# A change to a kernel

A Trainium2 kernel in raw Bass. Each change is traced through the code before it is run; then its result is given, and at the end why.

## The inputs

The reference program's inputs, by name, type and shape:

~~~text
x: float32 [32, 128, 128]
ctx_1024: float32 [32, 128, 128]
L0_xattn_Wq: float32 [128, 128]
L0_xattn_Wk: float32 [128, 128]
L0_xattn_Wv: float32 [128, 128]
L0_xattn_Wo: float32 [128, 128]
L0_ffn_norm_weight: float32 [128]
L0_ffn_router_w: float32 [8, 128]
L0_ffn_sw1: float32 [128, 512]
L0_ffn_sb1: float32 [512]
L0_ffn_sw2: float32 [512, 128]
L0_ffn_sb2: float32 [128]
L0_ffn_ew1: float32 [8, 128, 512]
L0_ffn_eb1: float32 [8, 512]
L0_ffn_ew2: float32 [8, 512, 128]
L0_ffn_eb2: float32 [8, 128]
L1_xattn_w_q: float32 [128, 128]
L1_xattn_w_k: float32 [128, 128]
L1_xattn_w_v: float32 [128, 128]
L1_xattn_w_o: float32 [128, 128]
L1_ffn_Wg: float32 [8, 128]
L1_ffn_ln_scale: float32 [8, 128]
L1_ffn_ln_bias: float32 [8, 128]
L1_ffn_W1: float32 [8, 128, 32]
L1_ffn_b1: float32 [8, 32]
L1_ffn_W2: float32 [8, 32, 128]
L1_ffn_b2: float32 [8, 128]
~~~

## The kernel

This version passes the check below. Parts that the changes do not touch are left out, as marked.

~~~python
from contextlib import ExitStack
import numpy as np
import concourse.bass as bass
from concourse import mybir
P = 128
B = 32
H, D = 16, 8
BLK = 8
GB = 4
G = B // GB
GT = GB * P
E0, HID = 8, 512
NE = E0 + 1
# ... lines 14 to 20 stand in the diff
EARLY_STATS = 22
V_COLS = 2 * (D + 1)
V_HALF = BLK * V_COLS + D + 1
Q_TERMS = (0, 0, 0, 1, 1, 2)
K_TERMS = (0, 1, 2, 0, 1, 0)
TILE = P // 2
SCORE_ROWS = TILE - 2
STACKS = 2 * len(Q_TERMS)
MAX_ROWS = 2 * 2 * BLK
CHUNK = 4
# ... lines 31 to 36 left out
CHUNKS_OUT = 2
# ... lines 38 to 46 left out
def wait(eng, sem, value):
    if not (isinstance(value, int) and value <= 0):
        eng.wait_ge(sem, value)
# ... lines 50 to 56 left out
class Kernel:
    def __init__(self, nc, ins, out):
        self.nc, self.ins, self.out = nc, ins, out
        self.ctx = ExitStack()
        self.open_sems = []
    def sb(self, name, shape, dtype=F32):
        return self.ctx.enter_context(self.nc.sbuf_tensor(name, shape, dtype))
# ... lines 64 to 70 left out
    def sems(self, prefix, names):
        return {n: self.sem(f"{prefix}_{n}") for n in names.split()}
# ... lines 73 to 83 left out
            self.temp = self.sb("temp", [P, 8, GT])
            self.attn_w = self.sb("attn_w", [P, 6, P])
            self.rope_t = self.sb("rope_t", [P, 2, P])
            self.ident = self.sb("ident", [P, P])
            self.ident16 = self.sb("ident16", [P, P], BF16)
            self.q_stack = self.sb("q_stack", [P, SLOTS, BLK * GT], BF16)
            self.k_stack = self.sb("k_stack", [P, SLOTS, BLK * GT], BF16)
            self.one_rows = self.sb("one_rows", [P, 2], BF16)
            self.nmT = self.sb("nmT", [MAX_ROWS, 2, P], BF16)
# ... lines 93 to 99 left out
            self.half = self.sb("half", [P, 8])
# ... lines 101 to 113 left out
    def consts(self):
# ... lines 115 to 117 left out
        pair = self.sb("one_pair", [P, 2])
        with nc.Block() as block:
            @block.gpsimd
            def _(pool):
# ... lines 122 to 129 left out
                nc.gpsimd.tensor_tensor(pair[:], self.ident[:, SCORE_ROWS:TILE], self.ident[:, TILE + SCORE_ROWS:P],
                                        ALU.add).then_inc(done, 1)
                pool.wait_ge(done, 6)
                nc.gpsimd.tensor_tensor(self.one_rows[:], pair[:, 0:1].to_broadcast([P, 2]),
                                        pair[:, 1:2].to_broadcast([P, 2]), ALU.add).then_inc(done, 1)
                nc.gpsimd.memset(self.half[:], -0.5).then_inc(done, 1)
# ... lines 136 to 143 left out
    def half_statistics(self, dve, u):
        nc, e = self.nc, self.early
        wait(dve, e["mv"], u - 1)
        for j in range(2):
            last = nc.vector.bn_stats(self.fbn[:, u % 2, j], self.x[:, 2 * u + j])
        last.then_inc(e["stats"], 1)
        dve.wait_ge(e["stats"], u + 1)
        for j in range(2):
            last = nc.vector.bn_aggr(self.fmv[:, 2 * u + j], self.fbn[:, u % 2, j])
        last.then_inc(e["mv"], 1)
    def inverse_scales(self, pool, n):
        nc, e = self.nc, self.early
        first, end = SCALES_AT[n], SCALES_AT[n + 1]
        pool.wait_ge(e["mv"], end // 2)
        nc.gpsimd.tensor_scalar(self.fveps[:, first:end], self.fmv[:, first:end, 1], 1.0 + EPS_RMS, EPS_LN * EPS_RMS,
                                ALU.mult, ALU.add).then_inc(e["veps"], 1)
        pool.wait_ge(e["veps"], n + 1)
        nc.gpsimd.tensor_tensor(self.fscale[:, first:end], self.fveps[:, first:end],
                                self.half[:, 0:1].to_broadcast([P, end - first]), ALU.pow).then_inc(e["scale"], 1)
    def attention(self, l):
        nc, ps = self.nc, self.psum
        rope = l == 0
        s = self.sems(f"a{l}", """w_in stats mv veps rstd xn xn_tr c_tr xT cT mm_q mm_k v_mm
            t1_q t2_q rot_q t1_k t2_k rot_k high_q high_k rest_q rest_k mid_q mid_k low_q low_k v_out
            zeroed p1 negmax nm_zero split_high split nm_tr nm_out
            p2 exps v_zero v_st pv u_out u_tr den y y_tr yT o_mm x_add routed0 routed""")
        x_in = [self.sem(f"a{l}_x_in{g}") for g in range(G)]
        c_in = [self.sem(f"a{l}_c_in{r}") for r in range(2)]
        stacked = [self.sem(f"a{l}_stacked{r}") for r in range(SLOTS)]
        gathered = [self.sem(f"a{l}_gathered{r}") for r in range(YG)]
        nm_sent = [self.sem(f"a{l}_nm_sent{r}") for r in range(2)]
# ... lines 175 to 182 stand in the diff
        with ExitStack() as local:
            def sb(name, shape, dtype=F32):
                return local.enter_context(nc.sbuf_tensor(f"a{l}_{name}", shape, dtype))
            v_all = sb("v", [P, B, P])
            parts = [sb(f"{n}_parts", [P, 2, 3, GT], BF16) for n in "qk"]
            q_stack, k_stack, nmT = self.q_stack, self.k_stack, self.nmT
            bn = sb("bn", [P, 2, GB, 6])
            mv = sb("mv", [P, 2, GB, 2])
            veps = sb("veps", [P, 2, GB])
            rstd = sb("rstd", [P, 2, GB])
            negmax = sb("negmax", [P, 2, 2, BLK])
            nm_cols = sb("nm_cols", [P, 2, P], BF16)
            nm_parts = nm_cols[:, :, 0:MAX_ROWS].rearrange("p r (a n b) -> p r a n b", a=2, n=2)
# ... lines 196 to 205 stand in the diff
            rest = [sb(f"rest_{n}", [P, GT]) for n in "qk"]
            if l == 1:
                self.ffn1_buffers(sb)
            w_q, w_qs, w_k, w_ks, w_v, w_o = (self.attn_w[:, n] for n in range(6))
            weights = ((w_q, w_qs), (w_k, w_ks))
            cos4 = self.rope_t[:, 0:1].to_broadcast([P, GB, P])
            sin4 = self.rope_t[:, 1:2].to_broadcast([P, GB, P])
# ... lines 213 to 221 stand in the diff
            def four(ap):
                return ap.rearrange("p (b t) -> p b t", b=GB)
            def at(t, offset, first=0):
                g, j = (t - offset) // GB + 2, (t - offset) % GB
# ... lines 226 to 231 stand in the diff
                @block.sync
                def _(sp):
                    def load_c(g):
                        wait(sp, s["c_tr"], g - 1)
                        sp.dma_start(four(self.c_in[:, g % 2]), self.ins["ctx"][:, bass.ts(g, GB)],
                                     ).then_inc(c_in[g % 2], 16)
                    if l == 0:
                        sp.dma_start(self.x[:, 0:GB], self.ins["x"][:, 0:GB]).then_inc(x_in[0], 16)
                    load_c(0)
                    sp.dma_start(self.attn_w[:], self.ins[f"attn_w{l}"]).then_inc(s["w_in"], 16)
                    if rope:
                        sp.dma_start(self.rope_t[:], self.ins["rope"]).then_inc(s["w_in"], 16)
                    load_c(1)
                    if l == 1:
                        self.ffn1_load(sp)
                    if l == 0:
                        for g in range(1, G):
                            sp.dma_start(self.x[:, bass.ts(g, GB)], self.ins["x"][:, bass.ts(g, GB)],
                                         ).then_inc(x_in[g], 16)
                    def stack(g, w, part):
                        slot = g % SLOTS
                        sp.wait_ge(s[("high_", "mid_", "low_")[part] + qk[w]], g + 1)
                        if part == 0 and w == 1:
                            if l == 0:
                                sp.wait_ge(cleared[slot], 2)
                            wait(sp, s["p2"], 2 * GB * (g - SLOTS + 1))
                        for t in range(len(Q_TERMS)):
                            if (Q_TERMS, K_TERMS)[w][t] != part:
# ... lines 260 to 271 stand in the diff
                def _(pool):
                    nc.gpsimd.memset(nm_cols[:], 0.0).then_inc(s["nm_zero"], 1)
                    nc.gpsimd.memset(v_st[:], 0.0).then_inc(s["v_zero"], 1)
                    pool.wait_ge(s["v_zero"], 1)
                    pool.wait_ge(s["nm_zero"], 1)
                    for r in range(2):
                        nc.gpsimd.memset(v_heads[:, r, :, :, D:D + 1], 1.0).then_inc(s["v_st"], 1)
# ... lines 279 to 284 left out
                    def inverse_std(g):
                        pool.wait_ge(s["mv"], GB * (g + 1))
                        nc.gpsimd.tensor_scalar(veps[:, g % 2], mv[:, g % 2, :, 1], EPS_LN, None, ALU.add).then_inc(s["veps"], 1)
                        pool.wait_ge(s["veps"], g + 1)
                        wait(pool, s["xn"], 2 * (g - 1))
                        nc.gpsimd.tensor_tensor(rstd[:, g % 2], veps[:, g % 2], self.half[:, 0:GB], ALU.pow).then_inc(s["rstd"], 1)
                    def rotate(w, g):
                        n = qk[w]
                        pool.wait_ge(s["t1_" + n], g + 1)
                        pool.wait_ge(s["t2_" + n], g + 1)
                        nc.gpsimd.tensor_tensor(rot[w][:], rot[w][:], t2[w][:], ALU.add).then_inc(s["rot_" + n], 1)
                    def remainder(w, g):
# ... lines 297 to 306 left out
                    def values(b):
                        pool.wait_ge(s["v_out"], b // GB + 1)
                        if b == 0:
                            pool.wait_ge(s["v_st"], 2)
                        wait(pool, s["pv"], 2 * (b - 1))
                        nc.gpsimd.tensor_copy(v_heads[:, b % 2, :, :, 0:D],
                                              v_all[:, b].rearrange("p (n m d) -> p n m d", n=2, d=D),
                                              ).then_inc(s["v_st"], 1)
                    def split(b):
# ... lines 316 to 318 left out
                        nc.gpsimd.tensor_copy(nm_parts[:, r, :, 0], negmax[:, r]).then_inc(s["split_high"], 1)
                        pool.wait_ge(s["split_high"], b + 1)
                        nc.gpsimd.tensor_tensor(nm_parts[:, r, :, 1], negmax[:, r], nm_parts[:, r, :, 0],
# ... lines 322 to 332 stand in the diff
                                rotate(w, g)
                            g = at(t, offset + HIGH_AT)
                            if rope and g is not None:
                                remainder(w, g)
# ... lines 337 to 343 stand in the diff
                            gather(t + GATHER)
                        if l == 1 and t == 0:
# ... lines 346 to 352 left out
                def _(act):
                    def copy_c(g):
                        act.wait_ge(s["c_tr"], g + 1)
                        wait(act, s["v_mm"], g - 1)
                        wait(act, s["mm_k"], (2 if rope else 1) * (g - 1))
                        nc.scalar.activation(self.cT[:, g % 2], ps[:, B_BANK], ACT.Copy).then_inc(s["cT"], 1)
                    def copy_x(g):
                        act.wait_ge(s["xn_tr"], g + 1)
                        wait(act, s["mm_q"], (2 if rope else 1) * (g - 1))
                        nc.scalar.activation(self.xT[:, g % 2], ps[:, B_BANK], ACT.Copy).then_inc(s["xT"], 1)
                    def copy_v(g):
                        act.wait_ge(s["v_mm"], g + 1)
                        nc.scalar.activation(v_all[:, bass.ts(g, GB)], four(ps[:, B_BANK]), ACT.Copy).then_inc(s["v_out"], 1)
                    def high(w, g):
                        n = qk[w]
                        act.wait_ge(s[("rot_" if rope else "mm_") + n], g + 1)
                        if g >= 2:
                            slot, turns = ring(g - 2)
                            act.wait_ge(stacked[slot], 16 * STACKS * turns)
                        nc.scalar.activation(parts[w][:, g % 2, 0], rot[w][:] if rope else ps[:, A_BANK],
                                             ACT.Copy).then_inc(s["high_" + n], 1)
                    def middle(w, g):
                        n = qk[w]
                        act.wait_ge(s["rest_" + n], g + 1)
                        nc.scalar.activation(parts[w][:, g % 2, 1], rest[w][:], ACT.Copy).then_inc(s["mid_" + n], 1)
                    def exp(b, half):
                        act.wait_ge(s["p2"], 2 * b + half + 1)
                        wait(act, s["pv"], 2 * (b - 2) + half + 1)
                        nc.scalar.activation(pt[:, b % 2, half].rearrange("p a b t -> p a (b t)"),
# ... lines 382 to 415 stand in the diff
                            g = at(t, offset + HIGH_AT)
                            if g is not None:
                                high(w, g)
# ... lines 419 to 436 stand in the diff
                            act.dma_start(rows[:, bass.ts(t // GB, n)], self.zeros[:].unsqueeze(1).to_broadcast([P, n, P]),
                                          ).then_inc(self.cleared_rows, 16)
                        if l == 1 and t == 4:
                            self.ffn1_weights_act(act)
                    if l == 1:
                        self.ffn1_act(act, B_BANK, A_BANK, P1_BANK, PV_BANK)
                @block.vector
                def _(dve):
                    def routed(b):
                        dve.wait_ge(gathered[b % YG], 32 * ((b - HALF) // YG + 1))
                        nc.vector.scalar_tensor_tensor(self.x[:, b], yg[:, b % YG, 0], self.gates[:, b, 0:1],
                                                       self.x[:, b], ALU.mult, ALU.add).then_inc(s["routed0"], 1)
                    def routed_second(b):
                        dve.wait_ge(s["routed0"], b - HALF + 1)
                        nc.vector.scalar_tensor_tensor(self.x[:, b], yg[:, b % YG, 1], self.gates[:, b, 1:2],
                                                       self.x[:, b], ALU.mult, ALU.add).then_inc(s["routed"], 1)
                    def statistics(g, j):
# ... lines 454 to 460 left out
                        nc.vector.bn_stats(bn[:, g % 2, j], self.x[:, b]).then_inc(s["stats"], 1)
                        dve.wait_ge(s["stats"], b + 1)
                        wait(dve, s["rstd"], g - 1)
                        wait(dve, s["xn"], 2 * (g - 1))
                        nc.vector.bn_aggr(mv[:, g % 2, j], bn[:, g % 2, j]).then_inc(s["mv"], 1)
                    def norm(g, half):
                        dve.wait_ge(s["mv"], GB * (g + 1))
                        dve.wait_ge(s["rstd"], g + 1)
                        wait(dve, s["xn_tr"], g)
                        for j in (2 * half, 2 * half + 1):
                            last = nc.vector.tensor_scalar(self.xn[:, j * P:(j + 1) * P], self.x[:, GB * g + j],
                                                           mv[:, g % 2, j, 0:1], rstd[:, g % 2, j:j + 1], ALU.subtract, ALU.mult)
                        last.then_inc(s["xn"], 1)
                    def rotate(w, g):
                        n = qk[w]
                        dve.wait_ge(s["mm_" + n], 2 * g + 1)
                        wait(dve, s["high_" + n], g)
                        wait(dve, s["rest_" + n], g)
                        nc.vector.tensor_tensor(four(rot[w][:]), four(ps[:, A_BANK]), cos4, ALU.mult,
                                                ).then_inc(s["t1_" + n], 1)
                    def rotate_swapped(w, g):
                        n = qk[w]
                        dve.wait_ge(s["mm_" + n], 2 * g + 2)
                        wait(dve, s["rot_" + n], g)
                        nc.vector.tensor_tensor(four(t2[w][:]), four(ps[:, A_BANK]), sin4, ALU.mult,
                                                ).then_inc(s["t2_" + n], 1)
                    def remainder(w, g):
# ... lines 488 to 492 left out
                    def maxima(b, unit):
                        bank = p1_bank(b, unit)
                        dve.wait_ge(s["p1"], 2 * b + unit + 1)
                        if unit == 0:
                            wait(dve, s["split"], b - 1)
# ... lines 498 to 513 stand in the diff
                        for slot in (0, 2):
                            nc.vector.tensor_copy(k_stack[:, slot].bitcast(F32), one_word).then_inc(cleared[slot], 1)
                    if rope:
# ... lines 517 to 550 stand in the diff
                            self.ffn1_weights_dve(dve, TAIL_BANK)
                        if l == 1 and t >= B:
# ... lines 553 to 556 left out
                    if l == 1:
                        first_statistics(2)
                        self.ffn1_dve(dve, s["x_add"], A_BANK, P2_BANK, TAIL_BANK)
                @block.tensor
                def _(pe):
                    def a_free(t):
                        for w, offset in ((1, K_AT), (0, Q_AT)):
                            g = at(t, offset)
                            if g is not None:
                                pe.wait_ge(s[("t1_" if rope else "rest_") + qk[w]], g + 1)
# ... lines 567 to 574 left out
                    def transpose_c(g):
                        pe.wait_ge(c_in[g % 2], 16 * (g // 2 + 1))
                        self.transpose_in(pe, B_BANK, self.c_in[:, g % 2]).then_inc(s["c_tr"], 1)
                    def transpose_x(g):
                        pe.wait_ge(s["xn"], 2 * g + 2)
                        self.transpose_in(pe, B_BANK, self.xn).then_inc(s["xn_tr"], 1)
# ... lines 581 to 593 left out
                    def p1(b, unit):
                        if b == LATE and unit == 1:
                            pe.wait_ge(s["t2_q" if rope else "rest_q"], G)
                            pe.wait_ge(s["xT"], G)
# ... lines 598 to 600 left out
                        else:
                            wait(pe, s["negmax"], 2 * b + (unit if b < LATE else 0))
# ... lines 603 to 611 left out
                    def p2(b, half):
                        pe.wait_ge(nm_sent[b % 2], 32 * (b // 2 + 1))
                        wait(pe, s["exps"], 2 * b + half)
                        for j in range(4):
                            for par in range(2):
                                blk = 4 * half + j
                                last = nc.tensor.matmul(ps[:, P2_BANK + par, bass.ts(j, P)],
                                                        cols(k_stack, b, blk, par, TILE),
                                                        cols(q_stack, b, blk, par, TILE),
                                                        start=True, stop=True, tile_position=(TILE * par, 0))
                        last.then_inc(s["p2"], 1)
                    def pv(b, half):
# ... lines 624 to 630 stand in the diff
                                c0 = (V_HALF - D - 1) * par + V_COLS * (4 * half + j)
                                last = nc.tensor.matmul(ps[32 * j:32 * j + V_COLS, PV_BANK, bass.ts(half, P)],
                                                        v_st[:, b % 2, c0:c0 + V_COLS], pt[:, b % 2, half, par, j],
                                                        start=par == 0, stop=par == 1, tile_position=(0, 32 * j))
# ... lines 635 to 659 stand in the diff
                            for n in range(WARM):
                                nc.tensor.matmul(ps[:, TAIL_BANK, bass.ts(n % GB, P)], self.ident16[:], self.ident16[:],
# ... lines 662 to 678 stand in the diff
                                if g is not None:
# ... lines 680 to 704 stand in the diff
        nc, ps = self.nc, self.psum
        s = self.sems("f0", """small_in b2_src bias_in sel tri iota b_hi b_rest b_mid b_low rows_zero
            b2_in sw_in w_in xn xn_tr xT logit_mm prob
            top eq rank best m0 left m1 mask total rtot prefix scan small pos slot block_of
# ... lines 709 to 711 left out
        stored = [self.sem(f"f0_stored{r}") for r in range(CHUNKS_OUT)]
# ... lines 713 to 718 left out
        xn = self.x_norm
        with ExitStack() as local:
            def sb(name, shape, dtype=F32):
                return local.enter_context(nc.sbuf_tensor(f"f0_{name}", shape, dtype))
# ... lines 723 to 732 left out
            mv, scale = self.fmv, self.fscale
# ... lines 734 to 749 left out
            pos = self.temp[:, 3, 0:E0 * HALF]
            small = sb("small", [P, 10, E0])
            slotf = sb("slotf", [P, B, 2])
            after = sb("after", [1, HSLOT, E0 - 1], BF16)
# ... lines 754 to 756 left out
            w2 = sb("w2", [P, NE, HID])
            xT = sb("xT", [P, G, GT])
# ... lines 759 to 765 stand in the diff
            yg = xT[:].rearrange("p (n g) (j d) -> p n (g j) d", n=2, d=P)
            tiles = [slice(HALF * i, HALF * (i + 1)) for i in range(2)]
            with nc.Block() as block:
                @block.sync
                def _(sp):
                    for dst, name in ((rw[:], "f0_rw"), (nw[:], "f0_nw")):
                        sp.dma_start(dst, self.ins[name]).then_inc(s["small_in"], 16)
                    sp.dma_start(b2_src[:], self.ins["f0_b2"][SH:NE]).then_inc(s["b2_src"], 16)
                    sp.dma_start(w1[:, SH, 0:HID], self.ins["f0_w1"][:, SH]).then_inc(s["sw_in"], 16)
                    sp.dma_start(w2[:, SH], self.ins["f0_w2"][:, SH]).then_inc(s["sw_in"], 16)
                    sp.dma_start(w1[:, :, HID:HID + HB], self.ins["f0_b1"].rearrange("p (e h) -> p e h", e=NE),
                                 ).then_inc(s["bias_in"], 16)
                    sp.wait_ge(s["b_low"], 1)
                    sp.wait_ge(s["rows_zero"], 1)
                    for part in range(3):
                        sp.dma_start(b2_shared[part:part + 1], b_parts[:, part]).then_inc(s["b2_in"], 16)
                    for e in range(E0):
                        sp.dma_start(w1[:, e, 0:HID], self.ins["f0_w1"][:, e]).then_inc(s["w_in"], 16)
                        sp.dma_start(w2[:, e], self.ins["f0_w2"][:, e]).then_inc(s["w_in"], 16)
                    sp.dma_start(b2_all[:], self.ins["f0_b2"][0:E0].unsqueeze(0).to_broadcast([P, E0, P]),
                                 ).then_inc(s["w_in"], 16)
                    def load(c):
                        first, end = chunk_blocks(c)
                        r = c % CHUNKS_IN * CHUNK
                        sp.dma_start(chunks[:, r:r + end - first], xs_rows[:, first:end]).then_inc(chunk_in[c % CHUNKS_IN], 16)
                    for c in range(NCHUNK):
                        if c % HCHUNK == 0:
                            sp.wait_ge(self.scattered[c // HCHUNK], 16 * 2 * HALF)
# ... lines 794 to 903 left out
                def _(dve):
                    def norm(g):
                        dve.wait_ge(self.early["mv"], 2 * (g + 1))
                        dve.wait_ge(self.early["scale"], 1 if g < 4 else 2 if g < 7 else 3)
                        for j in range(GB):
                            b = GB * g + j
                            last = nc.vector.tensor_scalar(xn[:, b], self.x[:, b], mv[:, b, 0:1], scale[:, b:b + 1],
                                                           ALU.subtract, ALU.mult)
                        last.then_inc(s["xn"], 1)
# ... lines 913 to 1007 left out
                        nc.vector.tensor_copy(self.slots[:, tiles[p]], slotf[:, tiles[p]]).then_inc(s["slot"], 1)
# ... lines 1009 to 1051 left out
                    def block_weights(k):
                        slot = slot_of(k)
# ... lines 1054 to 1093 left out
                def _(pe):
# ... lines 1095 to 1173 left out
                    def block_transpose(k):
                        slot = slot_of(k)
# ... lines 1176 to 1186 left out
                    def block_up(k):
                        slot = slot_of(k)
# ... lines 1189 to 1243 left out
        f.mv = sb("f1_mv", [P, 2, GB, 2])
        f.veps = sb("f1_veps", [P, 2, GB])
        f.rstd = sb("f1_rstd", [P, 2, GB])
        f.xh = sb("f1_xh", [P, 2, GT])
        f.xT = sb("f1_xT", [P, 2, GT])
# ... lines 1249 to 1278 left out
        nc, ps, f = self.nc, self.psum, self.f1
# ... lines 1280 to 1293 left out
        nc, ps, f = self.nc, self.psum, self.f1
# ... lines 1295 to 1304 left out
        for part in range(3):
# ... lines 1306 to 1317 left out
        nc, ps, f = self.nc, self.psum, self.f1
# ... lines 1319 to 1347 left out
    def ffn1_norms(self, dve, x_add):
# ... lines 1349 to 1360 left out
        def norm(g):
            dve.wait_ge(f.s["mv"], g + 1)
            dve.wait_ge(f.s["rstd"], g + 1)
            wait(dve, f.s["xh_tr"], g - 1)
            for j in range(GB):
                last = nc.vector.tensor_scalar(f.xh[:, g % 2, bass.ts(j, P)], self.x[:, GB * g + j],
                                               f.mv[:, g % 2, j, 0:1], f.rstd[:, g % 2, j:j + 1], ALU.subtract, ALU.mult)
            last.then_inc(f.s["xh"], 1)
        return statistics, norm
    def ffn1_dve(self, dve, x_add, GATE_BANK, SPREAD_BANK, BACK_BANK):
        nc, ps, f = self.nc, self.psum, self.f1
        statistics, norm = self.ffn1_norms(dve, x_add)
# ... lines 1373 to 1396 left out
        def add_x(g):
            dve.wait_ge(f.s["back"], g + 1)
            nc.vector.tensor_tensor(self.x[:, bass.ts(g, GB)], ps[:, BACK_BANK].rearrange("p (j n) -> p j n", j=GB),
                                    self.x[:, bass.ts(g, GB)], ALU.add).then_inc(f.s["out"], 1)
# ... lines 1401 to 1413 left out
        nc, ps, f = self.nc, self.psum, self.f1
# ... lines 1415 to 1497 left out
def kernel(**inputs):
# ... lines 1499 to 1531 left out
    ins = {n: nc.dram_tensor(f"in_{n}", v.shape, mybir.dt.from_np(v.dtype), kind="ExternalInput").ap()
# ... lines 1533 to 1535 left out
    got = run_bass_kernel_spmd(nc, [{f"in_{n}": v for n, v in arrays.items()}], core_ids=[0]).results[0]["out"]
    return np.ascontiguousarray(got.transpose(1, 0, 2))
~~~

## The check

Each version is built for the chip and then run in the instruction-level simulator with its race detector on. The run must end, and the outputs must be finite and agree with the reference within bounds. A version can fail by a data race, a semaphore race, a deadlock, NaN or inf, wrong values, a read of memory that it has not written, or a refusal by the build. The simulator fills memory that was never written with NaN and refuses most reads of bytes that still belong to an earlier tile.

## Change 1, to the kernel above

~~~diff
--- before.py
+++ after.py
@@ -14,7 +14,7 @@
 HB = HID // P
 E1, H1 = 8, 32
 NB1 = E1 * H1 // P
-SLOTS = 3
+SLOTS = 4
 YG = 8
 WARM = 10
 SCALES_AT = (0, 16, 28, 32)
@@ -175,8 +175,8 @@
         cleared = [self.sem(f"a{l}_cleared{r}") for r in range(SLOTS)] if l == 0 else None
         C_AT, V_AT, K_AT, Q_AT, X_AT = (-4, -1, -2, 0, -2) if rope else (-4, -1, -2, 4, 2)
         STAT_AT, NORM_AT = (-9, -4) if rope else (-6, -1)
-        HIGH_AT = 3 if rope else 1
-        MID_AT = 4 if rope else 2
+        HIGH_AT = 3 if rope else 0
+        MID_AT = 4 if rope else 1
         LATE = 22 if rope else 26
         GATHER = 20
         FIRST = -17
@@ -196,10 +196,10 @@
             v_st = sb("v_st", [P, 2, 2 * V_HALF])
             v_par = v_st[:].rearrange("p r (n x) -> p r n x", n=2)[:, :, :, 0:BLK * V_COLS]
             v_heads = v_par.rearrange("p r n (m c) -> p r n m c", c=V_COLS)
-            u = sb("u", [P, 2, P])
-            rden = sb("rden", [P, BLK, 2])
-            y = sb("y", [P, P])
-            yT = sb("yT", [P, P])
+            u = sb("u", [P, 2, 2, P])
+            rden = sb("rden", [P, 2 * BLK, 2])
+            y = sb("y", [P, 2, 2, P // 2])
+            yT = sb("yT", [P, 2, P])
             yg = sb("yg", [P, YG, 2, P]) if l == 1 else None
             t2 = [sb(f"t2_{n}", [P, GT]) for n in "qk"] if rope else None
             rot = [sb(f"rot_{n}", [P, GT]) for n in "qk"] if rope else None
@@ -213,9 +213,8 @@
             pt = self.temp[:].rearrange("p (r h a) (b t) -> p r h a b t", r=2, h=2, b=4)
             P1_BANK, P2_BANK, A_BANK, B_BANK, PV_BANK, TAIL_BANK = 0, 2, 4, 5, 6, 7
             nm_psum = ps[:, PV_BANK].bitcast(BF16)[:, 4 * P:5 * P]
-            sums = ps[:, TAIL_BANK, 0:2 * P].rearrange("p (m c) -> p m c", c=32)[:, :, 0:V_COLS].rearrange(
-                "p m (n d) -> p m n d", n=2)
-            y_heads = y[:].rearrange("p (n m d) -> p m n d", n=2, m=BLK)
+            sums = ps[:, TAIL_BANK].rearrange("p (m c) -> p m c", c=32)[:, :, 0:V_COLS].rearrange("p m (n d) -> p m n d", n=2)
+            y_heads = y[:].rearrange("p n i (m d) -> p (i m) n d", m=BLK)
             zero_word = self.zero[:].to_broadcast([P, BLK * GT // 2])
             one_word = self.one_rows[:].bitcast(F32).to_broadcast([P, BLK * GT // 2])
             qk = "qk"
@@ -226,6 +225,9 @@
                 return g if j == first and 0 <= g < G else None
             def p1_bank(b, unit):
                 return A_BANK if b >= LATE and unit == 1 else P1_BANK
+            def pair(t, offset):
+                k = (t - offset) // 2
+                return k if (t - offset) % 2 == 0 and 0 <= k < B // 2 else None
             def ring(g):
                 return g % SLOTS, g // SLOTS + 1
             with nc.Block() as block:
@@ -260,12 +262,28 @@
                                 continue
                             sp.dma_start((q_stack, k_stack)[w][t:P:BLK, slot], parts[w][:, g % 2, part],
                                          ).then_inc(stacked[slot], 16)
-                    for g in range(G):
-                        if g + 2 < G:
+                    def send_nm(b):
+                        r = b % 2
+                        sp.wait_ge(s["nm_out"], b + 1)
+                        wait(sp, s["p2"], 2 * (b - SLOTS * GB) + 2)
+                        for n in range(2):
+                            rows = q_stack[SCORE_ROWS + n:P:TILE, b // GB % SLOTS].rearrange(
+                                "p (b j t) -> p b j t", b=BLK, j=GB)[:, :, b % GB]
+                            sp.dma_start(rows, nmT[2 * BLK * n:2 * BLK * (n + 1), r]).then_inc(nm_sent[r], 16)
+                    for t in range(FIRST, B + 2):
+                        g = at(t, C_AT + 1)
+                        if g is not None and g + 2 < G:
                             load_c(g + 2)
-                        for w in (1, 0):
-                            for part in range(3):
-                                stack(g, w, part)
+                        for w, offset in ((1, K_AT), (0, Q_AT)):
+                            g = at(t, offset + HIGH_AT)
+                            if g is not None:
+                                stack(g, w, 0)
+                            g = at(t, offset + MID_AT)
+                            if g is not None:
+                                stack(g, w, 1)
+                                stack(g, w, 2)
+                        if 0 <= t - 1 < B:
+                            send_nm(t - 1)
                     if l == 1:
                         self.ffn1_store(sp)
                 @block.gpsimd
@@ -322,11 +340,11 @@
                                                 ALU.subtract).then_inc(s["split"], 1)
                     if l == 0:
                         nc.gpsimd.memset(q_stack[:, 2].bitcast(F32), 0.0).then_inc(cleared[2], 1)
-                    for t in range(FIRST, B + 2):
+                    for t in range(FIRST, B + 3):
                         if 0 <= t - 1 < B:
                             split(t - 1)
-                        if 0 <= t - 2 < B:
-                            values(t - 2)
+                        if 0 <= t - 3 < B:
+                            values(t - 3)
                         for w, offset in ((1, K_AT), (0, Q_AT)):
                             g = at(t, offset + 2)
                             if rope and g is not None:
@@ -337,7 +355,7 @@
                             g = at(t, offset + MID_AT)
                             if g is not None:
                                 low(w, g)
-                        g = at(t, STAT_AT + 3)
+                        g = at(t, STAT_AT + 4)
                         if g is not None:
                             inverse_std(g)
                         if l == 1 and HALF <= t + GATHER < B:
@@ -382,34 +400,32 @@
                                              ps[:, P2_BANK:P2_BANK + 2], ACT.Exp, scale=SCALE).then_inc(s["exps"], 1)
                     def copy_u(b):
                         act.wait_ge(s["pv"], 2 * b + 2)
-                        wait(act, s["u_tr"], b)
-                        nc.scalar.activation(u[:].rearrange("p a t -> p (a t)"), ps[:, PV_BANK, 0:2 * P], ACT.Copy,
+                        wait(act, s["u_tr"], b // 2)
+                        nc.scalar.activation(u[:, b % 2].rearrange("p a t -> p (a t)"), ps[:, PV_BANK, 0:2 * P], ACT.Copy,
                                              ).then_inc(s["u_out"], 1)
                     def copy_nm(b):
                         r = b % 2
                         act.wait_ge(s["nm_tr"], b + 1)
                         wait(act, nm_sent[r], 32 * (b // 2))
                         nc.scalar.activation(nmT[:, r], nm_psum[0:MAX_ROWS], ACT.Copy).then_inc(s["nm_out"], 1)
-                    def send_nm(b):
-                        r = b % 2
-                        act.wait_ge(s["nm_out"], b + 1)
-                        wait(act, s["p2"], 2 * (b - SLOTS * GB) + 2)
-                        for n in range(2):
-                            rows = q_stack[SCORE_ROWS + n:P:TILE, b // GB % SLOTS].rearrange(
-                                "p (b j t) -> p b j t", b=BLK, j=GB)[:, :, b % GB]
-                            act.dma_start(rows, nmT[2 * BLK * n:2 * BLK * (n + 1), r]).then_inc(nm_sent[r], 16)
-                    def copy_yT(b):
-                        act.wait_ge(s["y_tr"], b + 1)
-                        wait(act, s["o_mm"], b)
-                        nc.scalar.activation(yT[:], ps[:, TAIL_BANK, 0:P], ACT.Copy).then_inc(s["yT"], 1)
+                    def copy_yT(k):
+                        act.wait_ge(s["y_tr"], k + 1)
+                        wait(act, s["o_mm"], k)
+                        nc.scalar.activation(yT[:].rearrange("p i t -> p (i t)"), ps[:, TAIL_BANK, 0:2 * P], ACT.Copy,
+                                             ).then_inc(s["yT"], 1)
                     if l == 0:
                         for slot in range(2):
                             nc.scalar.activation(q_stack[:, slot].bitcast(F32), zero_word, ACT.Copy,
                                                  ).then_inc(cleared[slot], 1)
                         nc.scalar.activation(k_stack[:, 1].bitcast(F32), one_word, ACT.Copy).then_inc(cleared[1], 1)
-                    for t in range(FIRST, B + 4):
+                    for t in range(FIRST, B + 6):
+                        if 0 <= t - 5 < B:
+                            copy_u(t - 5)
+                        k = pair(t, 7)
+                        if k is not None:
+                            copy_yT(k)
                         if 0 <= t - 3 < B:
-                            exp(t - 3, 1)
+                            exp(t - 3, 0)
                         if 0 <= t - 1 < B:
                             copy_nm(t - 1)
                         for w, offset in ((1, K_AT), (0, Q_AT)):
@@ -419,18 +435,12 @@
                             g = at(t, offset + MID_AT)
                             if g is not None:
                                 middle(w, g)
+                        if 0 <= t - 3 < B:
+                            exp(t - 3, 1)
                         for piece, offset in ((copy_c, C_AT), (copy_v, V_AT), (copy_x, X_AT)):
-                            g = at(t, offset + 1)
+                            g = at(t, offset)
                             if g is not None:
                                 piece(g)
-                        if 0 <= t - 1 < B:
-                            send_nm(t - 1)
-                        if 0 <= t - 2 < B:
-                            exp(t - 2, 0)
-                        if 0 <= t - 3 < B:
-                            copy_u(t - 3)
-                        if 0 <= t - 4 < B:
-                            copy_yT(t - 4)
                         n = NSLOT * GB // B
                         if l == 0 and t >= 0 and t % GB == 1 and t < B:
                             rows = self.xs[:].rearrange("(c p) d -> p c d", p=P)
@@ -498,16 +508,19 @@
                         nc.vector.tensor_reduce(negmax[:, b % 2, :, 4 * unit:4 * unit + 4],
                                                 ps[:, bank:bank + 2].rearrange("p n (b t) -> p n b t", b=4),
                                                 AX, ALU.max, negate=True).then_inc(s["negmax"], 1)
-                    def add_x(b):
-                        dve.wait_ge(s["o_mm"], b + 1)
-                        nc.vector.tensor_tensor(self.x[:, b], ps[:, TAIL_BANK, 2 * P:3 * P], self.x[:, b], ALU.add,
-                                                ).then_inc(s["x_add"], 1)
-                    def normalise(b):
-                        dve.wait_ge(s["u_tr"], b + 1)
+                    def add_x(k):
+                        dve.wait_ge(s["o_mm"], k + 1)
+                        nc.vector.tensor_tensor(self.x[:, 2 * k:2 * k + 2],
+                                                ps[:, TAIL_BANK, 2 * P:4 * P].rearrange("p (i n) -> p i n", i=2),
+                                                self.x[:, 2 * k:2 * k + 2], ALU.add).then_inc(s["x_add"], 2)
+                    def reciprocals(k):
+                        dve.wait_ge(s["u_tr"], k + 1)
                         nc.vector.reciprocal(rden[:], sums[:, :, :, D]).then_inc(s["den"], 1)
-                        dve.wait_ge(s["den"], b + 1)
-                        wait(dve, s["y_tr"], b)
-                        nc.vector.tensor_tensor(y_heads, sums[:, :, :, 0:D], rden[:].unsqueeze(3).to_broadcast([P, BLK, 2, D]),
+                    def normalise(k):
+                        dve.wait_ge(s["den"], k + 1)
+                        wait(dve, s["y_tr"], k)
+                        nc.vector.tensor_tensor(y_heads, sums[:, :, :, 0:D],
+                                                rden[:].unsqueeze(3).to_broadcast([P, 2 * BLK, 2, D]),
                                                 ALU.mult).then_inc(s["y"], 1)
                     nc.vector.memset(ps[:, PV_BANK], 0.0).then_inc(s["zeroed"], 1)
                     if l == 0:
@@ -517,34 +530,38 @@
                         dve.wait_ge(s["w_in"], 32)
                     if l == 1:
                         first_statistics, first_norm = self.ffn1_norms(dve, s["x_add"])
-                    for t in range(FIRST, B + 4):
+                    for t in range(FIRST, B + 6):
                         if 0 <= t < B:
                             maxima(t, 0)
-                        if 0 <= t - 4 < B:
-                            normalise(t - 4)
+                        k = pair(t, 6)
+                        if k is not None:
+                            reciprocals(k)
+                        for half in range(2):
+                            g = at(t, NORM_AT + half)
+                            if g is not None:
+                                norm(g, half)
+                        if k is not None:
+                            normalise(k)
+                        k = pair(t, 7)
+                        if k is not None:
+                            add_x(k)
+                        if 0 <= t < B:
+                            maxima(t, 1)
+                        for w, offset in ((1, K_AT), (0, Q_AT)):
+                            g = at(t, offset)
+                            if g is not None:
+                                (rotate if rope else remainder)(w, g)
+                            g = at(t, offset + 1)
+                            if rope and g is not None:
+                                rotate_swapped(w, g)
                         for j in range(GB):
                             g = at(t, STAT_AT + j)
                             if g is not None:
                                 statistics(g, j)
-                        for half in range(2):
-                            g = at(t, NORM_AT + half)
-                            if g is not None:
-                                norm(g, half)
-                        if 0 <= t < B:
-                            maxima(t, 1)
-                        for w, offset in ((1, K_AT), (0, Q_AT)):
-                            g = at(t, offset)
-                            if rope and g is not None:
-                                rotate(w, g)
-                            g = at(t, offset + 1)
-                            if g is not None:
-                                (rotate_swapped if rope else remainder)(w, g)
-                        if 0 <= t - 4 < B:
-                            add_x(t - 4)
                         if l == 0 and t >= EARLY_STATS:
                             u = t - EARLY_STATS
                             for unit in ((u,) if t < B else range(2 * u - 10, 2 * u - 8)):
-                                if 2 * unit + 1 <= min(t - 4, SCALES_AT[2] - 1):
+                                if 2 * unit + 1 <= min(t - 6, SCALES_AT[2] - 1):
                                     dve.wait_ge(s["x_add"], 2 * unit + 2)
                                     self.half_statistics(dve, unit)
                         if l == 1 and t == 0:
@@ -624,7 +641,7 @@
                         if half == 0:
                             pe.wait_ge(s["v_st"], b + 3)
                             wait(pe, s["u_out"], b)
-                            pe.wait_ge(s["nm_out"], min(b + 3, B))
+                            pe.wait_ge(s["nm_out"], min(b + 4, B))
                         pe.wait_ge(s["exps"], 2 * b + half + 1)
                         for par in range(2):
                             for j in range(4):
@@ -635,25 +652,31 @@
                         last.then_inc(s["pv"], 1)
                     def transpose_nm(b):
                         pe.wait_ge(s["split"], b + 1)
-                        wait(pe, s["u_out"], b - 2)
+                        wait(pe, s["u_out"], b - 3)
                         wait(pe, s["nm_out"], b)
                         nc.tensor.transpose(nm_psum, nm_cols[:, b % 2], self.ident16[:]).then_inc(s["nm_tr"], 1)
-                    def output(b):
-                        pe.wait_ge(s["yT"], b + 1)
-                        nc.tensor.matmul(ps[:, TAIL_BANK, 2 * P:3 * P], yT[:], w_o, start=True, stop=True
-                                         ).then_inc(s["o_mm"], 1)
-                    def transpose_u(b):
-                        pe.wait_ge(s["u_out"], b + 1)
-                        if l == 1 and b == 0:
+                    def output(k):
+                        pe.wait_ge(s["yT"], k + 1)
+                        for i in range(2):
+                            last = nc.tensor.matmul(ps[:, TAIL_BANK, (2 + i) * P:(3 + i) * P], yT[:, i], w_o,
+                                                    start=True, stop=True)
+                        last.then_inc(s["o_mm"], 1)
+                    def transpose_u(k):
+                        pe.wait_ge(s["u_out"], 2 * k + 2)
+                        if l == 1 and k == 0:
                             pe.wait_ge(self.f1.s["bias"], 1)
-                        wait(pe, s["x_add"], b)
-                        for n in range(2):
-                            last = nc.tensor.transpose(ps[:, TAIL_BANK, bass.ts(n, P)], u[:, n], self.ident[:])
+                        wait(pe, s["x_add"], 2 * k)
+                        for i in range(2):
+                            for n in range(2):
+                                last = nc.tensor.transpose(ps[:, TAIL_BANK, (2 * i + n) * P:(2 * i + n + 1) * P], u[:, i, n],
+                                                           self.ident[:])
                         last.then_inc(s["u_tr"], 1)
-                    def transpose_y(b):
-                        pe.wait_ge(s["y"], b + 1)
-                        nc.tensor.transpose(ps[:, TAIL_BANK, 0:P], y[:], self.ident[:]).then_inc(s["y_tr"], 1)
-                    for t in range(FIRST, B + 4):
+                    def transpose_y(k):
+                        pe.wait_ge(s["y"], k + 1)
+                        for i in range(2):
+                            last = nc.tensor.transpose(ps[:, TAIL_BANK, bass.ts(i, P)], y[:, :, i], self.ident[:])
+                        last.then_inc(s["y_tr"], 1)
+                    for t in range(FIRST, B + 6):
                         if t == -12:
                             pe.wait_ge(s["w_in"], 32 if rope else 16)
                         if t < 0:
@@ -662,17 +685,19 @@
                                                  start=True, stop=True)
                         if l == 1 and t == 0:
                             self.ffn1_weights_pe(pe, TAIL_BANK)
-                        if 0 <= t - 3 < B:
-                            p2(t - 3, 1)
                         if 0 <= t < B:
                             if t % GB == 0:
                                 slot, turns = ring(t // GB)
                                 pe.wait_ge(stacked[slot], 16 * STACKS * turns)
                             p1(t, 0)
-                        if 0 <= t - 1 < B:
-                            if t == 1:
-                                pe.wait_ge(s["zeroed"], 1)
-                            transpose_nm(t - 1)
+                        if 0 <= t - 3 < B:
+                            p2(t - 3, 0)
+                        k = pair(t, 6)
+                        if k is not None:
+                            transpose_u(k)
+                        k = pair(t, 7)
+                        if k is not None:
+                            output(k)
                         for w, offset in ((1, K_AT), (0, Q_AT)):
                             for swapped in range(2 if rope else 1):
                                 g = at(t, offset + swapped)
@@ -680,25 +705,26 @@
                                     for back in range(1, GB):
                                         a_free(t - back)
                                     product(w, g, swapped)
-                        if 0 <= t - 4 < B:
-                            transpose_u(t - 4)
+                        if 0 <= t - 1 < B:
+                            if t == 1:
+                                pe.wait_ge(s["zeroed"], 1)
+                            transpose_nm(t - 1)
                         if 0 <= t < B:
                             p1(t, 1)
-                        if 0 <= t - 2 < B:
-                            p2(t - 2, 0)
                         if 0 <= t - 3 < B:
-                            pv(t - 3, 0)
-                            pv(t - 3, 1)
-                        if 0 <= t - 4 < B:
-                            transpose_y(t - 4)
+                            p2(t - 3, 1)
                         for piece, offset in ((transpose_c, C_AT), (product_v, V_AT), (transpose_x, X_AT)):
                             g = at(t, offset)
                             if g is not None:
                                 for back in range(1, GB):
                                     b_free(t - back)
                                 piece(g)
+                        k = pair(t, 6)
+                        if k is not None:
+                            transpose_y(k)
                         if 0 <= t - 4 < B:
-                            output(t - 4)
+                            pv(t - 4, 0)
+                            pv(t - 4, 1)
                     if l == 1:
                         self.ffn1_pe(pe, s, B_BANK, A_BANK, P1_BANK, P2_BANK, PV_BANK, TAIL_BANK)
     def ffn0(self):
@@ -759,7 +785,7 @@
             h = sb("h", [P, 2, HB, GT])
             bxT = sb("bxT", [P, 2, P])
             bw = sb("bw", [P, 2, HID + HB])
-            y_out = sb("y_out", [P, CHUNKS_OUT * CHUNK, P])
+            y_out = self.temp[:, 4:6].rearrange("p a (k d) -> p (a k) d", d=P)
             chunks = xn[:, 0:CHUNKS_IN * CHUNK]
             xs_rows = self.xs[:].rearrange("(c p) d -> p c d", p=P)
             ys_rows = self.ys[:].rearrange("(c p) d -> p c d", p=P)
~~~

### Trace

1. The hunks, in diff order.
- `SLOTS = 4`: first sizes of `q_stack`, `k_stack`; lists `stacked`, `cleared`; `ring`; the p2 distances in `stack` and `send_nm`.
- `HIGH_AT`/`MID_AT` become 0/1 for layer 1.
- `u`, `rden`, `y`, `yT` hold two blocks; `sums` spans the whole TAIL_BANK; `y_heads` is reshaped.
- `pair(t, offset)` is new.
- SP: `send_nm` moves here and the stacking follows a t loop.
- Pool: loop to B+3, `values(t - 3)`, `inverse_std` at STAT_AT+4.
- ACT: `copy_u` at t-5, `copy_yT` per pair at 7, both `exp` halves at t-3, bank B copies one turn earlier.
- DVE: paired `add_x`, `reciprocals`, `normalise`; a new order of pieces; early statistics limit t-6.
- PE: `pv` at t-4, its `nm_out` wait at b+4, `transpose_nm` waiting for `u_out` b-3, paired tail pieces.
- ffn0: `y_out` becomes a view of `temp[:, 4:6]`.

2. Space. One slot is 8·512·2 = 8192 bytes, so the two stacks grow by 16384 bytes. `u` adds 1024, `y` 512, `yT` 512, `rden` 64 in attention; `y_out` gives back 8·128·4 = 4096 in ffn0. The net growth in ffn0 is 12288 bytes. Many allocations (lines 73 to 83, 93 to 99, 723 to 749) are left out, so no total against the 208 KiB can be formed. This stays an open risk.

3. Ring indices. `ring(3)` gives (3, 1) and `ring(7)` gives (3, 2). p1 at t=12 waits `stacked[3]` ≥ 16·12·1 = 192; twelve DMAs, six per operand, feed it. The count agrees once the stacking DMAs for g=3 are issued.

4. Are they issued in layer 0? `cleared` now has four semaphores. In `stack`, for part 0 and w=1, `if l == 0: sp.wait_ge(cleared[slot], 2)` is unconditional in g. The increments:
- ACT: `for slot in range(2)` on `q_stack[:, slot]` gives cleared[0] 1 and cleared[1] 1; `k_stack[:, 1]` gives cleared[1] a second.
- Pool: `q_stack[:, 2]` gives cleared[2] 1.
- DVE: `for slot in (0, 2)` on k_stack gives cleared[0] a second and cleared[2] a second.

The totals are 2, 2, 2, 0. Nothing printed increments `cleared[3]`. The old three slots already have exactly the two that the wait asks for, so no unseen increment is needed to explain the passing code.

5. When is that wait met? For K, `at(t, -2 + 3)` is g=3 when (t-1)//4+2 = 3 with remainder 0, so t=5. g=0, 1, 2 come at t=-7, -3, 1 and use slots 0, 1, 2, each reaching 2. At t=5 SP first waits `high_k` ≥ 4, then `cleared[3]` ≥ 2. The semaphore stays at 0, so SP stops there. `send_nm(4)`, later in the same turn, is never issued either.

6. Consequence on the other engines. PE's `p2(4, 0)` at t=7 waits `nm_sent[0]` ≥ 32·3 = 96. Blocks 0 and 2 gave 64, and block 4 is behind the stuck wait. PE stops in t=7 right after `p1(7, 0)`. ACT then waits for `p2`, while DVE and Pool starve. The kernel cannot end.

7. Does something race before t=7? PV_BANK: `pv(b)` waits `nm_out` ≥ b+4. At t=b+4 PE has already issued `transpose_nm(b+3)`, whose copy makes b+4, so the copy out of the bank ends before pv writes. `transpose_nm(b)` at t=b+1 waits `u_out` ≥ b-3. Pv issued so far ends at block b-4, whose `copy_u` is count b-3. The bank has been read by then, and the wait can be met.

8. Pair chain, k=0. `copy_u(0)` and `copy_u(1)` run in ACT turns 5 and 6, `transpose_u(0)` in PE turn 6 waits `u_out` ≥ 2, `reciprocals` and `normalise` follow at 6, `transpose_y(0)` waits `y` ≥ 1, and `copy_yT(0)`, `output(0)`, `add_x(0)` sit at 7. `transpose_u(1)` at t=8 waits `x_add` ≥ 2, which `add_x(0)` supplies with its increment of 2. `u[:, b % 2]` is reused after `u_tr` ≥ b//2: b=2 needs 1, the transpose of blocks 0 and 1. This closes.

9. Does the DVE read of `sums` meet PE in TAIL_BANK? `transpose_y` waits `y` ≥ k+1, after the read; `output` waits `yT`, after the ACT read; `add_x` waits `o_mm`. The bank passes between engines by completed semaphores. The PSUM page of the Trainium skill makes any two engines on one bank and quadrant at the same time a collision; none is found here. The PE transposes are fp32 and each output is taken before the next is needed.

10. `values(b)` at Pool t=b+3 waits `pv` ≥ 2(b-1), and pv(b-2) is issued in PE turn b+2. `pv(b, 0)` at t=b+4 waits `v_st` ≥ b+3: two ones-fills plus b+1 copies. Closes.

11. Could `send_nm` write a row of `q_stack` before its clearing? `nm_out` follows p1, which follows `stacked`, which follows `cleared` ≥ 2 for slots 0 to 2. Closed by `sp.wait_ge(cleared[slot], 2)`. The same line fails slot 3.

12. Early statistics: at t=33, units 12 and 13 need x up to block 27. The limit is min(27, 27), and `add_x(13)` runs at t=33 before them. Closes. The other readers of `temp[:, 4:6]` in ffn0 are left out, but ffn0 comes after the stuck block.

13. Weighing. The wait on `cleared[3]` is certain on every schedule: four slots, a threshold of 2, and no increment for index 3. It comes in layer 0 at SP turn 5, before anything in ffn0. The only thing that could precede it is a refusal for space, whose total cannot be formed. The forecast is a hang, with SP waiting for a slot that no engine clears and PE held behind it.

Verdict before the run: it deadlocks (chance of passing: 3 in 100).

### Result

The version was refused by the build.

~~~text
AssertionError: matmul: the stationary operand (lhsT) lowers to [[256, 128], [128, 2], [1, 64]], which must be a [K, M] pattern with exactly one free dimension (got 3 dims including the partition dim); slice or rearrange lhsT so its free dims merge (the compiler back end: "RHS AP can only have one free dimension")
  line 110, in build: self.attention(0)
  line 577, in attention: @block.tensor
  line 724, in _: transpose_y(k)
  line 677, in transpose_y: last = nc.tensor.transpose(ps[:, TAIL_BANK, bass.ts(i, P)], y[:, :, i], self.ident[:])
~~~

## Trying a fix

The message says that the stationary operand of a transpose has two free dimensions where one is allowed. Change 1 lays out `y` as n, i, 64 columns, so `y[:, :, i]` has two runs of 64 elements, 128 apart, in a 256-element row: `[[256, 128], [128, 2], [1, 64]]`. That order let i and m merge in `y_heads`. A repair has to make each block's 128 columns contiguous. With i outermost, i steps 128 while m covers 8·8 = 64, so they no longer merge, and `normalise` is split by block to keep three free dimensions. No other printed transpose has this slip. Step 4 also holds: `cleared[3]` gets none of its two increments, so slot 3 has to be cleared in both stacks.

~~~diff
--- before.py
+++ after.py
@@ -199,5 +199,5 @@
             u = sb("u", [P, 2, 2, P])
             rden = sb("rden", [P, 2 * BLK, 2])
-            y = sb("y", [P, 2, 2, P // 2])
+            y = sb("y", [P, 2, P])
             yT = sb("yT", [P, 2, P])
             yg = sb("yg", [P, YG, 2, P]) if l == 1 else None
@@ -215,5 +215,5 @@
             nm_psum = ps[:, PV_BANK].bitcast(BF16)[:, 4 * P:5 * P]
             sums = ps[:, TAIL_BANK].rearrange("p (m c) -> p m c", c=32)[:, :, 0:V_COLS].rearrange("p m (n d) -> p m n d", n=2)
-            y_heads = y[:].rearrange("p n i (m d) -> p (i m) n d", m=BLK)
+            y_heads = y[:].rearrange("p i (n m d) -> p i m n d", n=2, m=BLK)
             zero_word = self.zero[:].to_broadcast([P, BLK * GT // 2])
             one_word = self.one_rows[:].bitcast(F32).to_broadcast([P, BLK * GT // 2])
@@ -340,5 +340,6 @@
                                                 ALU.subtract).then_inc(s["split"], 1)
                     if l == 0:
-                        nc.gpsimd.memset(q_stack[:, 2].bitcast(F32), 0.0).then_inc(cleared[2], 1)
+                        for slot in (2, 3):
+                            nc.gpsimd.memset(q_stack[:, slot].bitcast(F32), 0.0).then_inc(cleared[slot], 1)
                     for t in range(FIRST, B + 3):
                         if 0 <= t - 1 < B:
@@ -520,10 +521,12 @@
                         dve.wait_ge(s["den"], k + 1)
                         wait(dve, s["y_tr"], k)
-                        nc.vector.tensor_tensor(y_heads, sums[:, :, :, 0:D],
-                                                rden[:].unsqueeze(3).to_broadcast([P, 2 * BLK, 2, D]),
-                                                ALU.mult).then_inc(s["y"], 1)
+                        for i in range(2):
+                            last = nc.vector.tensor_tensor(y_heads[:, i], sums[:, bass.ts(i, BLK), :, 0:D],
+                                                           rden[:, bass.ts(i, BLK)].unsqueeze(3).to_broadcast([P, BLK, 2, D]),
+                                                           ALU.mult)
+                        last.then_inc(s["y"], 1)
                     nc.vector.memset(ps[:, PV_BANK], 0.0).then_inc(s["zeroed"], 1)
                     if l == 0:
-                        for slot in (0, 2):
+                        for slot in (0, 2, 3):
                             nc.vector.tensor_copy(k_stack[:, slot].bitcast(F32), one_word).then_inc(cleared[slot], 1)
                     if rope:
@@ -675,5 +678,5 @@
                         pe.wait_ge(s["y"], k + 1)
                         for i in range(2):
-                            last = nc.tensor.transpose(ps[:, TAIL_BANK, bass.ts(i, P)], y[:, :, i], self.ident[:])
+                            last = nc.tensor.transpose(ps[:, TAIL_BANK, bass.ts(i, P)], y[:, i], self.ident[:])
                         last.then_inc(s["y_tr"], 1)
                     for t in range(FIRST, B + 6):
~~~

`y[:, i]` is one run of 128 elements in the n, m, d order that `w_o` had before the change. The second multiply alone raises `y`, after both halves on one engine. The clears bring `cleared[3]` to 2, so SP can pass its turn 5. `y` keeps its size and attention of layer 0 was already allocated. Left-out allocations, other uses of `temp[:, 4:6]` in ffn0, and the layer 1 order stay as risks. Chance of passing: 72 in 100.

The patched version passed the check.

The run confirms that the build takes `y[:, i]`, that the split multiply gives right values and that the space suffices; the patched version was not run on a chip. The patch cures the fault. The words that a repair has to make each block's 128 columns contiguous were too strict: the message asks for one free dimension, and contiguous columns are one way to get it. The patch gives up only the single multiply per pair in `normalise`. The two clears of slot 3 were not tested alone. ACT, which fills `k_stack[:, 1]`, could fill `k_stack[:, 3]` instead of DVE.

## Why change 1 failed

The rule comes from the message: a stationary operand (DoubleRow apart) must lower to exactly one free dimension once its free dims merge. The Trainium skill's TensorE page gives a transpose as `out = in.T @ identity` and a matmul as `lhsT.T @ rhs`, so the data stands where the stationary operand does. Before the change, `y` was `[P, P]` and `y[:]` was one contiguous run, which protected `transpose_y`.

On a chip. The build refuses this version, so no program exists and nothing reaches a chip.

The trace in hindsight. Step 8 passed over `transpose_y(0)` with its wait alone, and step 9 looked only at the bank it writes. Neither wrote out the pattern of `y[:, :, i]`; a legal operand was assumed. The printed `y = sb("y", [P, 2, 2, P // 2])`, beside the old contiguous `y[:]`, called for a legality check before any semaphore count.

Step 13 was wrong to say that only a refusal for space could precede the hang.

The second fault, in steps 4 to 6, stands in the printed code, but the hang it would cause was not run.

To carry over. When a change reshapes a buffer that feeds a transpose or matmul, write out the step and count of every sliced operand and check that the stationary one's free dimensions merge into one. Do this before counting semaphores, since a build refusal comes ahead of any hang.
